# A change to a kernel

A Trainium2 kernel in Tile for eight cores. Each change is traced through the code before it is run; then its result is given, and at the end why.

## The inputs

From the reference program:

~~~python
kernel_name = 'mk_decoder_postln_d1_seqx_r8_d7e14a'
~~~

The reference program's inputs, by name, type and shape, before any split over the cores:

~~~text
x: bfloat16 [2, 512, 128]
ctx_1024: bfloat16 [2, 154, 128]
L0_attn_wq: bfloat16 [128, 128]
L0_attn_wk: bfloat16 [128, 128]
L0_attn_wv: bfloat16 [128, 128]
L0_attn_in_proj_w: bfloat16 [384, 128]
L0_attn_in_proj_b: bfloat16 [384]
L0_attn_out_w: bfloat16 [128, 128]
L0_attn_out_b: bfloat16 [128]
L0_xattn_Wq: bfloat16 [128, 128]
L0_xattn_bq: bfloat16 [128]
L0_xattn_Wk: bfloat16 [128, 128]
L0_xattn_bk: bfloat16 [128]
L0_xattn_Wv: bfloat16 [128, 128]
L0_xattn_bv: bfloat16 [128]
L0_xattn_Wo: bfloat16 [128, 128]
L0_xattn_bo: bfloat16 [128]
L0_ffn_wg: bfloat16 [8, 128]
L0_ffn_w1: bfloat16 [8, 256, 128]
L0_ffn_w3: bfloat16 [8, 256, 128]
L0_ffn_w2: bfloat16 [8, 128, 256]
~~~

## The kernel

This version passes the check below.

~~~python
import math
from contextlib import ExitStack
import numpy as np
import ml_dtypes
import concourse.bass as bass
import concourse.tile as tile
from concourse import mybir
from concourse.masks import make_identity
from concourse.kernels.custom_comms.mesh import tile_mesh_allgather_device
F32 = mybir.dt.float32
BF = mybir.dt.bfloat16
F16 = mybir.dt.float16
FR = mybir.dt.float32r
ACT = mybir.ActivationFunctionType
ALU = mybir.AluOpType
AX = mybir.AxisListType
S, D, H, HD, NK, E, I = 512, 128, 16, 8, 154, 8, 256
NR = NK - 128
C0 = 45.0
EARLY = 30.0
CX = 3.0
NEG = -1.0e30
ISQ8 = 1.0 / math.sqrt(8.0)
def input_shard_spec():
    return {"x": ("core_a", None, None), "ctx_1024": ("core_a", None, None)}
def _tables():
    th = (10000.0 ** (-2.0 * (np.arange(64) - 1.0) / 128)).astype(np.float32)
    ang = np.arange(S, dtype=np.float32)[None, :] * np.repeat(th, 2)[:, None]
    c = np.cos(ang).astype(np.float32)
    s = np.sin(ang).astype(np.float32)
    s[0::2] *= -1.0
    cs = np.concatenate([c[:, 0:128], s[:, 0:128], c[:, 128:], s[:, 128:]], 1)
    inv = (1.0 / 10000.0 ** (np.arange(0, 8, 2, dtype=np.float32) / 8)).astype(np.float32)
    def la(n):
        a = (10.0 * (np.arange(n, dtype=np.float32) / n))[:, None] * inv[None, :]
        a = a.astype(np.float32)
        co, si = np.cos(a), np.sin(a)
        ct = np.concatenate([co, co], 1).T
        st = np.concatenate([-si, si], 1).T
        return np.tile(ct, (16, 1)).astype(np.float32), np.tile(st, (16, 1)).astype(np.float32)
    cx, sx = la(S)
    ck, sk = la(NK)
    xk = np.concatenate([ck, sk], 1)
    own = np.zeros((4, 128, 640), np.float32)
    for r in range(4):
        own[r, :, 0:128] = c[:, r::4]
        own[r, :, 128:256] = s[:, r::4]
        own[r, :, 384:512] = cx[:, r::4] * ISQ8
        own[r, :, 512:640] = sx[:, r::4] * ISQ8
        k = np.arange(32)[:, None]
        p = np.arange(128)[None, :]
        m = np.where(p > 4 * k + r, NEG, 0.0)
        m0 = m.copy()
        m0[0] = np.where(p[0] > r, NEG, EARLY)
        mm = np.tile(np.concatenate([m0, m], 1), (4, 1)).astype(ml_dtypes.bfloat16)
        own[r, :, 256:384] = np.ascontiguousarray(mm).view(np.float32)
    cb = np.zeros((128, 388), np.float32)
    cb[:, 0:128] = np.eye(128)
    for h in range(4):
        cb[:, 128 + h] = (np.arange(128) // 8 % 4) == h
    cb[:, 132:260] = np.tile(np.eye(32), (4, 4))
    pm = np.arange(128).reshape(16, 2, 4)[:, ::-1].reshape(-1)
    cb[np.arange(128), 260 + pm] = 1.0
    return cs, own, xk, cb.astype(ml_dtypes.bfloat16)
def _selectors():
    t = np.zeros((128, 2, 171), np.float32)
    for l in range(2):
        for g in range(4):
            for c in range(9):
                t[32 * g + 9 * l + c, l, 27 + 36 * g + c] = 1.0
    return t.reshape(128, 342)
def _full_mask():
    t = 4 * np.arange(128)[None, :, None] + np.arange(4)[:, None, None]
    return np.where(np.arange(S)[None, None, :] > t, NEG, 0.0).astype(ml_dtypes.bfloat16)
def kernel(tc, ins, outs):
    nc = tc.nc
    out = outs[0]
    cs_np, own_np, xk_np, cb_np = _tables()
    cs_d = nc.inline_tensor(cs_np, name="cs_tab")
    own_d = nc.inline_tensor(own_np, name="own_tab")
    xk_d = nc.inline_tensor(xk_np, name="xk_tab")
    cb_d = nc.inline_tensor(cb_np, name="cb_tab")
    sl_d = nc.inline_tensor(_selectors(), name="sl_tab")
    mf_d = nc.inline_tensor(_full_mask(), name="mf_tab")
    groups = [list(range(8))]
    with tc.tile_pool(name="sb", bufs=1) as sb, \
         tc.tile_pool(name="ps", bufs=1, space=bass.MemoryType.PSUM) as ps, \
         ExitStack() as wide:
        banks = [wide.enter_context(tc.tile_pool(name="ps2", bufs=1, space=bass.MemoryType.PSUM)), 3]
        T = lambda shape, dt, name: sb.tile(shape, dt, name=name)
        def P(shape, dt, name, tag):
            if tag == "s":
                return banks[0].tile(shape, dt, name=name, tag=tag, bufs=banks[1])
            return ps.tile(shape, dt, name=name, tag=tag, bufs=1)
        EN = mybir.EngineType
        stack = ExitStack()
        stack.enter_context(tc.manual_schedule(engines={EN.PE, EN.Activation, EN.DVE, EN.Pool, EN.SP}))
        x = ins["x"][0]
        xT = T([128, 512], BF, "xT")
        wn = T([128, 3, 128], BF, "wn")
        win = T([128, 3, 128], BF, "win")
        cs0 = T([128, 2, 128], F32, "cs0")
        cs1 = T([128, 2, 384], F32, "cs1")
        own = T([128, 256], F32, "own")
        msk = T([128, 256], BF, "msk")
        idb_t = T([128, 128], BF, "idb_t")
        ownx = T([128, 256], F32, "ownx")
        cb = T([128, 388], BF, "cb")
        won = T([128, 128], BF, "won")
        wxn = T([128, 4, 128], BF, "wxn")
        bi = T([128, 3], BF, "bi")
        bx = T([128, 3], BF, "bx")
        ctx = T([128, 2, 128], BF, "ctx")
        xk = T([128, 2, NK], F32, "xk")
        rows = T([1, 2, 128], BF, "rows")
        wg = T([8, 128], BF, "wg")
        w1T = T([128, 2048], BF, "w1T")
        w3T = T([128, 2048], BF, "w3T")
        w2T = T([128, 2, 1024], BF, "w2T")
        warm = T([128, 512], BF, "warm")
        ctxT = T([128, 2, 128], BF, "ctxT")
        slt = T([128, 2, 171], FR, "slt")
        epsc = T([128, 1], F32, "epsc")
        xq = T([128, 128], BF, "xq")
        idr = T([128, 128], FR, "idr")
        c0 = T([128, 2], F32, "c0")
        onesr = T([1, 128], BF, "onesr")
        va = T([128, 4, 8, 32], FR, "va")
        pT = T([128, 4, 16, 128], FR, "pT")
        biF = T([128, 3], F32, "biF")
        sel = T([128, 4], F32, "sel")
        sel1 = T([128, 4], F32, "sel1")
        idf = T([128, 128], F32, "idf")
        idb = idb_t[:]
        itile = cb[:, 132:260]
        nc.vector.memset(warm[:], 0.0)
        nc.vector.memset(c0[:, 0:1], -C0)
        nc.vector.memset(epsc[:], 1e-5)
        rv = nc.vector.snap(nc.vector.partition_id() % 4)
        rg = nc.gpsimd.snap(nc.gpsimd.partition_id() % 4)
        nc.sync.dma_start(out=xT[:], in_=x, transpose=True)
        nc.sync.dma_start(out=cs0[:].rearrange("p a b -> p (a b)"), in_=cs_d[:, 0:256])
        nc.scalar.dma_start(out=wn[:, 1, :], in_=ins["L0_attn_wk"][:, :])
        nc.scalar.dma_start(out=wn[:, 0, :], in_=ins["L0_attn_wq"][:, :])
        nc.scalar.preload_act_table_set("natural_log_exp_and_others")
        nc.scalar.dma_start(out=win[:, 0:2, :], in_=ins["L0_attn_in_proj_w"][0:256, :].rearrange("(k p) d -> p k d", p=128))
        nc.scalar.dma_start(out=cb[:], in_=cb_d[:, :])
        nc.scalar.dma_start(out=cs1[:].rearrange("p a b -> p (a b)"), in_=cs_d[:, 256:1024])
        rs = nc.sync.snap(nc.sync.partition_id() % 4)
        nc.sync.dma_start(out=msk[:], in_=own_d[bass.ds(rs, 1), :, 256:384].rearrange("o p f -> (o p) f").bitcast(BF))
        nc.sync.dma_start(out=wn[:, 2, :], in_=ins["L0_attn_wv"][:, :])
        nc.sync.dma_start(out=win[:, 2, :], in_=ins["L0_attn_in_proj_w"][256:384, :])
        nc.vector.memset(c0[:, 1:2], -CX)
        nc.vector.memset(ctxT[:, 1, :], 0.0)
        nc.vector.memset(ctx[:, 1, :], 0.0)
        nc.gpsimd.dma_start(out=own[:], in_=own_d[bass.ds(rg, 1), :, 0:256].rearrange("o p f -> (o p) f"))
        make_identity(nc, idb)
        nc.gpsimd.dma_start(out=bi[:], in_=ins["L0_attn_in_proj_b"].rearrange("(k p) -> p k", p=128), allow_slow_non_contiguous=True)
        nc.gpsimd.memset(onesr[:], 1.0)
        nc.gpsimd.memset(va[:].rearrange("p a b c -> p (a b c)").bitcast(F32), 1.0)
        nc.gpsimd.tensor_scalar(out=sel[:], in0=cb[:, 128:132], scalar1=ISQ8, scalar2=None, op0=ALU.mult)
        nc.gpsimd.tensor_copy(biF[:], bi[:])
        def wload(k, n):
            nc.gpsimd.dma_start(out=wxn[:, k, :], in_=ins["L0_xattn_" + n][:, :])
        def bload(k, n):
            with nc.allow_non_contiguous_dma(reason="bias columns"):
                nc.gpsimd.dma_start(out=bx[:, k:k + 1], in_=ins["L0_xattn_" + n][:].unsqueeze(1))
        wload(1, "Wk")
        nc.gpsimd.dma_start(out=ctx[:, 0, :], in_=ins["ctx_1024"][0, 0:128, :])
        nc.gpsimd.dma_start(out=ctx[0:NR, 1, :], in_=ins["ctx_1024"][0, 128:NK, :])
        bload(1, "bk")
        bload(0, "bq")
        bload(2, "bv")
        nc.gpsimd.dma_start(out=xk[:].rearrange("p a b -> p (a b)"), in_=xk_d[:, :])
        nc.gpsimd.dma_start(out=won[:], in_=ins["L0_attn_out_w"][:, :])
        nc.gpsimd.dma_start(out=rows[:, 0, :], in_=ins["L0_attn_out_b"][:].unsqueeze(0))
        wload(0, "Wq")
        wload(2, "Wv")
        wload(3, "Wo")
        nc.gpsimd.dma_start(out=rows[:, 1, :], in_=ins["L0_xattn_bo"][:].unsqueeze(0))
        nc.gpsimd.dma_start(out=wg[:], in_=ins["L0_ffn_wg"][:, :])
        nc.gpsimd.tensor_copy(sel1[:], cb[:, 128:132])
        nc.gpsimd.tensor_copy(idf[:], idb)
        nc.gpsimd.tensor_copy(idr[:], idb)
        kxm = T([128, 4, 160], F16, "kxm")
        nc.gpsimd.memset(kxm[:, :, NK:160], 0.0)
        vx = T([128, 16, 9], F16, "vx")
        nc.gpsimd.memset(vx[:, :, 8:9], 1.0)
        vxr = T([128, 4, 4, 9], F16, "vxr")
        nc.gpsimd.memset(vxr[:], 0.0)
        for g in range(4):
            nc.gpsimd.memset(vxr[32 * g:32 * g + NR, :, g, 8:9], 1.0)
        pwm = P([128, 512], F32, "pwm", "o")
        def keepwarm(n, n2=256):
            for _ in range(n):
                nc.tensor.matmul(pwm[:, 0:n2], warm[:, 0:128], warm[:, 0:n2], start=True, stop=True)
        keepwarm(5, 512)
        wT = T([128, 2, 128], BF, "wT")
        pwk = P([128, 2, 1024], BF, "pwk", "s")
        pwq = P([128, 2, 512], F32, "pwq", "s")
        pwqb = pwq[:, 0, 0:64].bitcast(BF)
        nc.tensor.transpose(pwk[:, 0, 0:128], wn[:, 1, :], idb)
        nc.vector.tensor_copy(wT[:, 1, :], pwk[:, 0, 0:128])
        nc.tensor.transpose(pwqb, wn[:, 0, :], idb)
        nc.vector.tensor_copy(wT[:, 0, :], pwqb)
        keepwarm(1)
        nc.vector.tensor_copy(xq[:], xT[:].rearrange("p (i r) -> p r i", r=4)[:, bass.ds(rv, 1), :].rearrange("p o i -> p (o i)"))
        pu = P([128, 2, 512], F32, "pu_k", "s")
        nc.tensor.matmul(pu[:, 0, :], wT[:, 1, :], xT[:], start=True, stop=True)
        nc.tensor.matmul(pu[:, 1, 0:128], wT[:, 0, :], xq[:], start=True, stop=True)
        tk0 = T([128, 2, 128], F32, "tk0")
        tk1 = T([128, 2, 384], F32, "tk1")
        tq = T([128, 2, 128], F32, "tq")
        kT = T([128, 512], F32, "kT")
        wis = T([128, 2, 128], BF, "wis")
        wiq = T([128, 2, 128], F32, "wiq")
        wik = T([128, 2, 128], F32, "wik")
        wiv = T([128, 128], FR, "wiv")
        pwi = P([128, 4, 128], BF, "pwi", "m")
        nc.vector.tensor_copy(wis[:].rearrange("p k (i two) -> p (k i) two", two=2),
                              win[:, 0:2, :].rearrange("p k (i two) -> p (k i) two", two=2)[:, :, ::-1])
        keepwarm(1)
        for k, w in enumerate((win[:, 0, :], wis[:, 0, :], win[:, 1, :], wis[:, 1, :])):
            nc.tensor.transpose(pwi[:, k, :], w, idb)
        nc.scalar.copy(wiq[:], pwi[:, 0:2, :])
        nc.scalar.copy(wik[:], pwi[:, 2:4, :])
        for a in range(2):
            nc.vector.tensor_tensor(tq[:, a, :], pu[:, 1, 0:128], own[:, 128 * a:128 * a + 128], ALU.mult)
        for a in range(2):
            nc.vector.tensor_tensor(tk0[:, a, :], pu[:, 0, 0:128], cs0[:, a, :], ALU.mult)
        nc.vector.memset(ownx[:, 0:1], 0.0)
        nc.sync.dma_start(out=ownx[:], in_=own_d[bass.ds(rs, 1), :, 384:640].rearrange("o p f -> (o p) f"))
        nc.sync.dma_start(out=slt[:].rearrange("p a b -> p (a b)").bitcast(F32), in_=sl_d[:, :])
        nc.vector.memset(w1T[:, 0:1], 0.0)
        nc.sync.dma_start(out=w1T[:], in_=ins["L0_ffn_w1"].rearrange("e i h -> (e i) h"), transpose=True)
        nc.sync.dma_start(out=w3T[:], in_=ins["L0_ffn_w3"].rearrange("e i h -> (e i) h"), transpose=True)
        nc.sync.dma_start(out=w2T[:], in_=ins["L0_ffn_w2"].rearrange("e h i -> (e h) i"), transpose=True)
        keepwarm(2)
        pq = P([128, 128], F32, "pq", "o")
        for a in range(2):
            nc.tensor.matmul(pq[:], wiq[:, a, :], tq[:, a, :], start=(a == 0), stop=(a == 1))
        nc.tensor.transpose(pwk[:, 1, 0:128], wn[:, 2, :], idb)
        pk0 = pwq[:, 1, 0:128]
        for a in range(2):
            nc.tensor.matmul(pk0, wik[:, a, :], tk0[:, a, :], start=(a == 0), stop=(a == 1))
        qb = T([128, 4, 128], F32, "qb")
        nc.vector.scalar_tensor_tensor(out=qb[:], in0=pq[:].unsqueeze(1).to_broadcast([128, 4, 128]), scalar=biF[:, 0:1],
                                       in1=sel[:].unsqueeze(2).to_broadcast([128, 4, 128]), op0=ALU.add, op1=ALU.mult)
        wvT = T([128, 128], BF, "wvT")
        wvs = T([128, 128], BF, "wvs")
        nc.scalar.copy(wvT[:], pwk[:, 1, 0:128])
        nc.scalar.copy(wvs[:].rearrange("p (i two) -> p i two", two=2), pwk[:, 1, 0:128].rearrange("p (i two) -> p i two", two=2)[:, :, ::-1])
        nc.scalar.activation(kT[:, 0:128], pk0, ACT.Identity, bias=biF[:, 1:2], scale=1.0)
        for a in range(2):
            nc.vector.tensor_tensor(tk1[:, a, :], pu[:, 0, 128:512], cs1[:, a, :], ALU.mult)
        tv = T([128, 2, 512], F32, "tv")
        yv = T([128, 512], FR, "yv")
        puv = P([128, 512], F32, "puv", "m")
        nc.tensor.matmul(puv[:], wvT[:], xT[:], start=True, stop=True)
        pwv = P([128, 128], BF, "pwv", "o")
        nc.tensor.transpose(pwv[:], win[:, 2, :], idb)
        nc.scalar.copy(wiv[:], pwv[:])
        nc.vector.tensor_tensor(tv[:, 0, 0:128], puv[:, 0:128], cs0[:, 0, :], ALU.mult)
        nc.vector.tensor_tensor(tv[:, 0, 128:512], puv[:, 128:512], cs1[:, 0, :], ALU.mult)
        def scores(j, parts=(0, 1), pre=lambda pair: None, between=lambda: None):
            nq = 128 - 32 * j
            pair = {b: P([128, 2, 512], F32, f"st{j}{b}", "s") for b in parts}
            pre(pair)
            if j == 0:
                for _ in range(1):
                    nc.tensor.matmul(pair[0][:, 0, 0:256], warm[:, 0:128], warm[:, 0:256], start=True, stop=True, skip_group_check=True)
            for bs in (parts,):
                view = {2 * b + k: pair[b][:, k, 0:4 * nq].rearrange("p (h q) -> p h q", h=4) for b in bs for k in range(2)}
                for g, v in view.items():
                    nc.tensor.matmul(v, kT[32 * g:32 * g + 32, 128 * j:128 * j + 128],
                                     qb[32 * g:32 * g + 32, :, 32 * j:128], start=True, stop=False, skip_group_check=True)
                for g, v in view.items():
                    r0 = 32 * g
                    nc.tensor.matmul(v[:, :, 0:32],
                                     msk[r0:r0 + 32, (0 if j == 0 else 128):(128 if j == 0 else 256)],
                                     itile[r0:r0 + 32, :].rearrange("p (h q) -> p h q", h=4), start=False, stop=True, skip_group_check=True)
            for b in parts:
                if b == 1:
                    between()
                nc.scalar.activation(pT[:, j, 8 * b:8 * b + 8, 32 * j:128].rearrange("p (g h) q -> p g h q", g=2),
                                     pair[b][:, :, 0:4 * nq].rearrange("p g (h q) -> p g h q", h=4), ACT.Exp, bias=c0[:, 0:1], scale=1.0)
        def pvs(j, hfs=(0, 1)):
            for hf in hfs:
                for g in range(4):
                    nc.tensor.matmul(po[hf][32 * g:32 * g + 32, :, 32 * j:128], va[:, j, 2 * g + hf, :],
                                     pT[:, j, 4 * g + 2 * hf:4 * g + 2 * hf + 2, 32 * j:128],
                                     start=(j == 0), stop=(j == 3), skip_group_check=True)
        scores(0)
        pk1 = pu[:, 1, 128:256]
        pk2 = P([128, 256], F32, "pk2", "m")
        puvs = P([128, 512], F32, "puvs", "o")
        for a in range(2):
            nc.tensor.matmul(pk1, wik[:, a, :], tk1[:, a, 0:128], start=(a == 0), stop=(a == 1))
        nc.vector.tensor_scalar(out=kT[:, 128:256], in0=pk1, scalar1=biF[:, 1:2], scalar2=None, op0=ALU.add)
        nc.tensor.matmul(puvs[:], wvs[:], xT[:], start=True, stop=True)
        nc.vector.tensor_tensor(tv[:, 1, 0:128], puvs[:, 0:128], cs0[:, 1, :], ALU.mult)
        nc.vector.tensor_tensor(tv[:, 1, 128:512], puvs[:, 128:512], cs1[:, 1, :], ALU.mult)
        nc.vector.tensor_tensor(yv[:], tv[:, 0, :], tv[:, 1, :], ALU.subtract)
        nc.tensor.matmul(pk2[:], wik[:, 0, :], tk1[:, 0, 128:384], start=True, stop=False)
        scores(1)
        nc.tensor.matmul(pk2[:], wik[:, 1, :], tk1[:, 1, 128:384], start=False, stop=True)
        for a in range(2):
            nc.vector.tensor_scalar(out=kT[:, 256 + 128 * a:384 + 128 * a], in0=pk2[:, 128 * a:128 * a + 128], scalar1=biF[:, 1:2], scalar2=None, op0=ALU.add)
        pv = P([128, 4, 128], F32, "pv", "o")
        for j in range(4):
            nc.tensor.matmul(pv[:, j, :], yv[:, 128 * j:128 * j + 128], wiv[:], start=(j == 0), stop=(j == 3), skip_group_check=True)
        nc.vector.tensor_copy(va[:, :, :, 0:18].rearrange("p j b (l e) -> p (j b) l e", l=2)[:, :, :, 0:8],
                              pv[:].rearrange("p j (b l d) -> p (j b) l d", l=2, d=8))
        wkT = T([128, 2, 128], BF, "wkT")
        bxF = T([128, 5], F32, "bxF")
        k1 = T([128, 2, NK], F32, "k1")
        kx = T([128, NK], F32, "kx")
        ptc = []
        def ctx_transposes(pair):
            ptc.append(pair[1][:, 0, 256:448].bitcast(BF).rearrange("p (k n) -> p k n", k=3))
            nc.tensor.transpose(ptc[0][:, 1, :], ctx[:, 1, :], idb)
            nc.tensor.transpose(ptc[0][:, 2, :], wxn[:, 1, :], idb)
            nc.tensor.transpose(ptc[0][:, 0, :], ctx[:, 0, :], idb)
        def ctx_copies():
            nc.vector.tensor_copy(wkT[:, 0, :], ptc[0][:, 2, :])
            nc.vector.tensor_copy(wkT[:, 1, :].rearrange("p (h a b) -> p h a b", a=2, b=4),
                                  ptc[0][:, 2, :].rearrange("p (h a b) -> p h a b", a=2, b=4)[:, :, ::-1, :])
            nc.vector.tensor_copy(ctxT[:, 0, :], ptc[0][:, 0, :])
            nc.vector.tensor_copy(ctxT[:, 1, :].rearrange("p (g k) -> p g k", g=4)[:, :, 0:NR],
                                  ptc[0][:, 1, 0:NR].unsqueeze(1).to_broadcast([128, 4, NR]))
        scores(2, pre=ctx_transposes, between=ctx_copies)
        po = [P([128, 2, 128], F32, f"po{hf}", "om"[hf]) for hf in range(2)]
        pvs(0, (0,))
        scores(3)
        pvs(0, (1,))
        pvs(1)
        for f in range(2):
            pvs(2, (f,))
            pvs(3, (f,))
        oS = T([128, 4, 128], FR, "oS")
        for f in range(2):
            nc.scalar.copy(oS[:, 2 * f:2 * f + 2, :], po[f][:])
        wxT = T([128, 4, 128], BF, "wxT")
        wqs = T([128, 128], BF, "wqs")
        woF = T([128, 2, 128], FR, "woF")
        woT = T([128, 128], BF, "woT")
        wgF = T([128, 8], F32, "wgF")
        ppA = P([128, 2, 1024], BF, "ppA", "s")
        pwo = ppA[:, 0, 0:128]
        pwx = ppA[:, 1, 0:512].rearrange("p (k d) -> p k d", k=4)
        nc.tensor.transpose(pwo, won[:], idb)
        for k in (0, 2, 3):
            nc.tensor.transpose(pwx[:, k, :], wxn[:, k, :], idb)
        nc.tensor.transpose(ppA[:, 0, 384:392], wg[:], idb[0:8, 0:8])
        nc.scalar.copy(woT[:], pwo)
        nc.scalar.copy(woF[:, 0, :], pwo)
        nc.scalar.copy(wxT[:, 0, :], pwx[:, 0, :])
        nc.scalar.copy(wqs[:].rearrange("p (h a b) -> p h a b", a=2, b=4),
                       pwx[:, 0, :].rearrange("p (h a b) -> p h a b", a=2, b=4)[:, :, ::-1, :])
        def prep_c():
            nc.scalar.copy(wxT[:, 2:4, :], pwx[:, 2:4, :])
            nc.scalar.copy(wgF[:], ppA[:, 0, 384:392])
            nc.gpsimd.tensor_copy(woF[:, 1, :], wxT[:, 3, :])
        def prep_v():
            pvx = P([128, 2, 128], F32, "pvx", "m")
            for c in range(2):
                nc.tensor.matmul(pvx[:, c, :], ctxT[:, c, :], wxT[:, 2, :], start=(c == 0), stop=(c == 1), skip_group_check=True)
            nc.scalar.copy(vx[:, :, 0:8], pvx[:, 0, :].rearrange("p (h d) -> p h d", d=8))
            for g in range(4):
                nc.scalar.copy(vxr[32 * g:32 * g + NR, :, g, 0:8], pvx[32 * g:32 * g + NR, 1, 32 * g:32 * g + 32].rearrange("p (h d) -> p h d", d=8))
        def stats(z, name):
            st6 = T([128, 6], F32, "st6" + name)
            mv = T([128, 2], F32, "mv" + name)
            lv = T([128, 1], F32, "lv" + name)
            rs_ = T([128, 1], F32, "rs" + name)
            nc.vector.bn_stats(st6[:], z[:])
            nc.vector.bn_aggr(mv[:], st6[:])
            nc.scalar.activation(lv[:], mv[:, 1:2], ACT.Ln, bias=epsc[:], scale=1.0)
            nc.scalar.activation(rs_[:], lv[:], ACT.Exp, scale=-0.5)
            return mv, rs_
        def layernorm(z, name, odt, dst=None, between=lambda: None):
            mv, rs_ = stats(z, name)
            o = dst if dst is not None else T([128, 128], odt, "ln" + name)
            between()
            nc.vector.tensor_scalar(out=o[:], in0=z[:], scalar1=mv[:, 0:1], scalar2=rs_[:], op0=ALU.subtract, op1=ALU.mult)
            return o
        def normed(z, name):
            mv, rs_ = stats(z, name)
            xc = T([128, 128], FR, "xc" + name)
            dg = T([128, 128], FR, "dg" + name)
            nc.vector.tensor_scalar(out=xc[:], in0=z[:], scalar1=mv[:, 0:1], scalar2=None, op0=ALU.subtract)
            nc.vector.tensor_scalar(out=dg[:], in0=idf[:], scalar1=rs_[:], scalar2=None, op0=ALU.mult)
            return xc, dg, mv
        pwm = P([128, 512], F32, "pwm2", "o")
        pout = P([128, 16, 9], F32, "pout", "s")
        for f in range(2):
            for l in range(2):
                a = 27 - 18 * f - 9 * l
                nc.tensor.matmul(pout[:].rearrange("p h c -> p (h c)"), oS[:, 2 * f + l, :], slt[:, l, a:a + 144], start=(f == 0 and l == 0), stop=(f == 1 and l == 1))
        r1 = T([128, 16], F32, "r1")
        nc.vector.reciprocal(r1[:], pout[:, :, 8])
        o16 = T([128, 16, 8], FR, "o16")
        nc.vector.tensor_tensor(o16[:], pout[:, :, 0:8], r1[:].unsqueeze(2).to_broadcast([128, 16, 8]), ALU.mult)
        pz = P([128, 128], F32, "pz", "m")
        nc.tensor.matmul(pz[:], xq[:], idb, start=True, stop=False)
        nc.tensor.matmul(pz[:], onesr[:], rows[:, 0, :], start=False, stop=False)
        ppB = P([128, 512], F32, "ppB", "s")
        pkx = ppB[:, 0:320].rearrange("p (a n) -> p a n", a=2)
        for a in range(2):
            nc.tensor.matmul(pkx[:, a, :], wkT[:, a, :], ctxT[:].rearrange("p a b -> p (a b)")[:, 0:160], start=(a == 0), stop=False, skip_group_check=True)
        nc.tensor.matmul(ppB[:, 320:323], idb, bx[:], start=False, stop=False, skip_group_check=True)
        nc.tensor.matmul(ppB[:, 323:325], cb[:, 260:388], bx[:, 0:2], start=False, stop=True, skip_group_check=True)
        nc.vector.tensor_copy(bxF[:], ppB[:, 320:325])
        nc.vector.scalar_tensor_tensor(out=k1[:, 0, :], in0=pkx[:, 0, 0:NK], scalar=bxF[:, 1:1+1], in1=xk[:, 0, :], op0=ALU.add, op1=ALU.mult)
        keepwarm(2)
        pto1 = P([128, 128], FR, "pto1", "s")
        nc.tensor.transpose(pto1[:], o16[:].rearrange("p h d -> p (h d)"), idr[:])
        keepwarm(1)
        oT = T([128, 128], FR, "oT")
        nc.vector.tensor_copy(oT[:], pto1[:])
        nc.vector.scalar_tensor_tensor(out=k1[:, 1, :], in0=pkx[:, 1, 0:NK], scalar=bxF[:, 4:4+1], in1=xk[:, 1, :], op0=ALU.add, op1=ALU.mult)
        nc.vector.tensor_tensor(kx[:], k1[:, 0, :], k1[:, 1, :], ALU.add)
        nc.tensor.matmul(pz[:], bi[:, 2:3].to_broadcast([128, 128]), woT[:], start=False, stop=False)
        nc.tensor.matmul(pz[:], oT[:], woF[:, 0, :], start=False, stop=True)
        prep_c()
        for h in range(4):
            nc.gpsimd.tensor_scalar(out=kxm[:, h, 0:NK], in0=kx[:], scalar1=sel1[:, h:h + 1], scalar2=None, op0=ALU.mult)
        xc1, dg1, mv1 = normed(pz, "1")
        okm = T([128, 33], F32, "okm")
        gmin = T([1, 1], F32, "gmin")
        flag = T([1, 1], mybir.dt.int32, "flag")
        def in_range(r, n, lo, hi, nm, dst):
            ok = T([128, 2, n], F32, nm)
            hold = nc.gpsimd.tensor_scalar(out=ok[:, 0, :], in0=r, scalar1=lo, scalar2=None, op0=ALU.is_ge)
            nc.gpsimd.tensor_scalar(out=ok[:, 1, :], in0=r, scalar1=hi, scalar2=None, op0=ALU.is_le)
            nc.gpsimd.tensor_tensor(dst, ok[:, 0, :], ok[:, 1, :], ALU.mult)
            return hold
        in_range(r1[:], 16, 1e-36, 1e30, "okr", okm[:, 16:32])
        keepwarm(8)
        prep_v()
        keepwarm(2)
        pt1 = P([128, 128], F32, "pt1", "s")
        nc.tensor.matmul(pt1[:], xc1[:], dg1[:], start=True, stop=True)
        keepwarm(3)
        x1T = T([128, 128], F16, "x1T")
        nc.vector.tensor_copy(x1T[:], pt1[:])
        def cross_q(src, nm):
            pqx = P([128, 2, 128], F32, "pqx" + nm, "s")
            nc.tensor.matmul(pqx[:, 0, :], wxT[:, 0, :], src[:], start=True, stop=False, skip_group_check=True)
            nc.tensor.matmul(pqx[:, 1, :], wqs[:], src[:], start=False, stop=True, skip_group_check=True)
            q = T([128, 2, 128], F16, "qx" + nm)
            for a, b in ((0, 0), (1, 3)):
                nc.vector.scalar_tensor_tensor(out=q[:, a, :], in0=pqx[:, a, :], scalar=bxF[:, b:b + 1], in1=ownx[:, 128 * a:128 * a + 128], op0=ALU.add, op1=ALU.mult)
            return q
        qx = cross_q(x1T, "")
        keepwarm(3)
        px = T([128, 5, 4, 128], F16, "px")
        sx = [P([128, 2, 512], F32, f"sx{b}", "s") for b in range(3)]
        pox = sx[1][:, 1, 0:144].rearrange("p (h e) -> p h e", e=9)
        def xmain(g0, t):
            for a in range(2):
                for h in range(4):
                    for b in range(2):
                        r0 = 32 * (g0 + b)
                        nc.tensor.matmul(t[:, b, 128 * h:128 * h + 128], kxm[r0:r0 + 32, h, 0:128], qx[r0:r0 + 32, a, :], start=(a == 0 and h == 0), stop=(a == 1 and h == 3), skip_group_check=True)
        def xpv(g):
            for h in range(4):
                nc.tensor.matmul(pox[:, 4 * g + h, :], px[:, g, h, :], vx[:, 4 * g + h, :], start=(g == 0 and h == 0), stop=(g == 3 and h == 3), skip_group_check=True)
        def xexp(g0, ng, src):
            nc.scalar.activation(px[:, g0:g0 + ng, :, :].rearrange("p g h q -> p g (h q)"), src, ACT.Exp, bias=c0[:, 1:2], scale=1.0)
        xmain(0, sx[0])
        for a in range(2):
            for h in range(4):
                for gg in range(4):
                    nc.tensor.matmul(sx[1][32 * gg:32 * gg + 32, 0, 128 * h:128 * h + 128], kxm[32 * gg:32 * gg + 32, h, 128:160], qx[32 * gg:32 * gg + 32, a, :],
                                     start=(a == 0 and h == 0), stop=(a == 1 and h == 3), skip_group_check=True)
        keepwarm(1)
        xmain(2, sx[2])
        pz2 = P([128, 128], F32, "pz2", "m")
        nc.tensor.matmul(pz2[:], dg1[:], xc1[:], start=True, stop=False)
        nc.tensor.matmul(pz2[:], bx[:, 2:3].to_broadcast([128, 128]), wxT[:, 3, :], start=False, stop=False)
        nc.tensor.matmul(pz2[:], onesr[:], rows[:, 1, :], start=False, stop=False)
        xexp(0, 2, sx[0][:])
        xexp(4, 1, sx[1][:, 0:1, :])
        xexp(2, 2, sx[2][:])
        keepwarm(4)
        xpv(0)
        xpv(1)
        for h in range(4):
            nc.tensor.matmul(pox.rearrange("p (g h) e -> p h g e", g=4)[:, h, :, :], px[:, 4, h, :], vxr[:, h, :, :], start=False, stop=False, skip_group_check=True)
        xpv(2)
        xpv(3)
        keepwarm(4)
        rx = T([128, 16], F32, "rx")
        nc.vector.reciprocal(rx[:], pox[:, :, 8])
        ox = T([128, 16, 8], FR, "ox")
        nc.vector.tensor_tensor(ox[:], pox[:, :, 0:8], rx[:].unsqueeze(2).to_broadcast([128, 16, 8]), ALU.mult)
        pto = P([128, 128], FR, "pto", "s")
        nc.tensor.transpose(pto[:], ox[:].rearrange("p h d -> p (h d)"), idr[:])
        keepwarm(2)
        oxT = T([128, 128], FR, "oxT")
        nc.vector.tensor_copy(oxT[:], pto[:])
        nc.tensor.matmul(pz2[:], oxT[:], woF[:, 1, :], start=False, stop=True)
        keepwarm(9)
        xc2, dg2, _ = normed(pz2, "2")
        nc.scalar.preload_act_table(ACT.Silu)
        nc.gpsimd.tensor_scalar(out=okm[:, 32:33], in0=mv1[:, 1:2], scalar1=1e30, scalar2=None, op0=ALU.is_le)
        hold = in_range(rx[:], 16, 1.7e-5, 2e3, "okx", okm[:, 0:16])
        hold = hold.ins
        for n in (16, 8, 4):
            nc.gpsimd.tensor_tensor(okm[:, 0:n], okm[:, 0:n], okm[:, n:2 * n], ALU.mult)
        nc.gpsimd.tensor_tensor(okm[:, 0:4], okm[:, 0:4], okm[:, 32:33].to_broadcast([128, 4]), ALU.mult)
        nc.gpsimd.tensor_reduce(gmin[:], okm[:, 0:4], axis=AX.XYZWC, op=ALU.add)
        nc.gpsimd.tensor_scalar(out=flag[:], in0=gmin[:], scalar1=511.5, scalar2=None, op0=ALU.is_lt)
        def experts(transposed, direct, nm):
            pt2 = P([128, 128], F32, nm + "pt2", "m")
            transposed(pt2)
            x2Tb = T([128, 128], BF, nm + "x2Tb")
            nc.vector.tensor_copy(x2Tb[:], pt2[:])
            x2T = T([128, 128], F32, nm + "x2T")
            nc.vector.tensor_copy(x2T[:], pt2[:])
            ew = T([128, 8], F32, nm + "ew")
            ewa = T([128, 8], F32, nm + "ewa")
            ewb = T([128, 8], F32, nm + "ewb")
            m8 = T([128, 8], F32, nm + "m8")
            dd = T([128, 1], F32, nm + "dd")
            thh = T([128, 1], F32, nm + "thh")
            pl = P([128, 8], F32, nm + "pl", "m")
            hid, act = {}, {}
            def hidden(e0, k):
                h = P([128, 512], F32, f"{nm}hh{e0}{k}", "s")
                for c in range(4):
                    cc = 2 * e0 + c
                    nc.tensor.matmul(h[:, 128 * c:128 * c + 128], (w1T, w3T)[k][:, 128 * cc:128 * cc + 128], x2Tb[:], start=(c == 0), stop=(c == 3), skip_group_check=True)
                hid[e0, k] = h
            def silu(e0, c0_, n):
                sl = T([128, 128 * n], BF, f"{nm}sl{e0}{c0_}")
                nc.scalar.activation(sl[:], hid[e0, 0][:, 128 * c0_:128 * (c0_ + n)], ACT.Silu)
                return sl
            def gate(e0, c0_, n, sl):
                aa = T([128, 128 * n], BF, f"{nm}aa{e0}{c0_}")
                nc.vector.tensor_tensor(aa[:], hid[e0, 1][:, 128 * c0_:128 * (c0_ + n)], sl if n == 2 else sl[:], ALU.mult)
                return aa
            def down(e0, n, aa, tag):
                py = P([128, n, 128], F32, f"{nm}py{e0}", tag)
                for c in range(2 * n):
                    e = e0 + c // 2
                    nc.tensor.matmul(py[:, c // 2, :], aa[:, 128 * c:128 * c + 128], w2T[:, c % 2, 128 * e:128 * e + 128], start=(c == 0), stop=(c == 2 * n - 1), skip_group_check=True)
                return py
            def scaled(e, src, eng):
                se = T([128, 128], FR, f"{nm}se{e}")
                if eng is nc.scalar:
                    nc.scalar.mul(se[:], src, ew[:, e:e + 1])
                else:
                    nc.vector.tensor_scalar(out=se[:], in0=src, scalar1=ew[:, e:e + 1], scalar2=None, op0=ALU.mult)
                return se
            def add(se, last=False):
                nc.tensor.matmul(zacc[:], idr[:], se[:], start=False, stop=last)
            zacc = P([128, 128], F32, nm + "zacc", "o")
            hidden(0, 0)
            nc.tensor.matmul(pl[:], x2T[:], wgF[:], start=True, stop=True)
            hidden(2, 0)
            hidden(0, 1)
            hidden(4, 0)
            hidden(2, 1)
            nc.vector.max(m8[:], pl[:])
            nc.vector.tensor_tensor(dd[:], m8[:, 0:1], m8[:, 1:2], ALU.subtract)
            nc.vector.tensor_scalar(out=ewb[:], in0=pl[:], scalar1=m8[:, 1:2], scalar2=0.5, op0=ALU.is_ge, op1=ALU.mult)
            nc.vector.scalar_tensor_tensor(out=ewa[:], in0=pl[:], scalar=m8[:, 0:1], in1=ewb[:], op0=ALU.is_ge, op1=ALU.subtract)
            sl0 = silu(0, 0, 4)
            sl2 = silu(2, 0, 4)
            nc.scalar.activation(thh[:], dd[:], ACT.Tanh, scale=0.5)
            hidden(6, 0)
            hidden(4, 1)
            direct(zacc)
            sl4 = silu(4, 0, 4)
            sl6 = silu(6, 0, 4)
            aa0 = gate(0, 0, 4, sl0)
            nc.gpsimd.tensor_scalar(out=ewa[:], in0=ewa[:], scalar1=thh[:], scalar2=None, op0=ALU.mult)
            nc.gpsimd.tensor_tensor(ew[:], ewa[:], ewb[:], ALU.add)
            py0 = down(0, 2, aa0, "m")
            hidden(6, 1)
            aa2 = gate(2, 0, 4, sl2)
            aa4 = gate(4, 0, 4, sl4)
            s0 = [scaled(k, py0[:, k, :], nc.scalar) for k in range(2)]
            py2 = down(2, 2, aa2, "s")
            s2 = [scaled(2 + k, py2[:, k, :], nc.scalar) for k in range(2)]
            py4, py5 = [down(4 + k, 1, aa4[:, 256 * k:256 * k + 256], "s") for k in range(2)]
            s4 = [scaled(4, py4[:, 0, :], nc.scalar), scaled(5, py5[:, 0, :], nc.scalar)]
            if not nm:
                nc.scalar.preload_act_table_set("natural_log_exp_and_others")
            aa6 = gate(6, 0, 2, sl6[:, 0:256])
            aa7 = gate(6, 2, 2, sl6[:, 256:512])
            py6 = down(6, 1, aa6, "m")
            for se in s0:
                add(se)
            py7 = down(7, 1, aa7, "s")
            for se in s2 + s4:
                add(se)
            add(scaled(6, py6[:, 0, :], nc.vector))
            add(scaled(7, py7[:, 0, :], nc.vector), True)
            return zacc
        def transposed(t):
            nc.tensor.matmul(t[:], xc2[:], dg2[:], start=True, stop=True)
        def direct(t):
            nc.tensor.matmul(t[:], dg2[:], xc2[:], start=True, stop=False)
        wide.close()
        banks[:] = [wide.enter_context(tc.tile_pool(name="ps1", bufs=1, space=bass.MemoryType.PSUM)), 6]
        acc = experts(transposed, direct, "")
        mine = T([128, 128], BF, "mine")
        rflag = []
        layernorm(acc, "3", BF, mine, lambda: rflag.append(nc.values_load(flag[0:1, 0:1], min_val=0, max_val=1)))
        stack.close()
        tc.hold_ready_signals(groups, hold)
        every = T([128, 8, 128], BF, "every")
        def slow_path():
            mf = T([128, 512], BF, "mf")
            nc.sync.dma_start(out=mf[:], in_=mf_d[bass.ds(rs, 1), :, :].rearrange("o p f -> (o p) f"))
            o1 = T([128, 128], F32, "f_o1")
            nm = T([128, 1], F32, "f_nm")
            sm = T([128, 1], F32, "f_sm")
            rc = T([128, 1], F32, "f_rc")
            pe = T([128, 512], F32, "f_pe")
            pet = T([128, 4, 128], F32, "f_pet")
            def softmax(sc, n):
                nc.vector.tensor_reduce(nm[:], sc, axis=AX.X, op=ALU.max)
                nc.vector.tensor_scalar(out=nm[:], in0=nm[:], scalar1=-1.0, scalar2=None, op0=ALU.mult)
                nc.scalar.activation(pe[:, 0:n], sc, ACT.Exp, bias=nm[:], scale=1.0, accum_out=sm[:])
                nc.vector.reciprocal(rc[:], sm[:])
                nc.vector.tensor_scalar(out=pe[:, 0:n], in0=pe[:, 0:n], scalar1=rc[:], scalar2=None, op0=ALU.mult)
            for h in range(16):
                g, hh = h // 4, h % 4
                r0 = 32 * g
                sc = P([128, 512], F32, f"f_sc{h}", "s")
                nc.tensor.matmul(sc[:], qb[r0:r0 + 32, hh, :], kT[r0:r0 + 32, :], start=True, stop=False, skip_group_check=True)
                nc.tensor.matmul(sc[:], idb, mf[:], start=False, stop=True, skip_group_check=True)
                softmax(sc[:], 512)
                pt = P([128, 4, 128], F32, f"f_pt{h}", "s")
                for c in range(4):
                    nc.tensor.transpose(pt[:, c, :], pe[:, 128 * c:128 * c + 128], idf[:])
                nc.vector.tensor_copy(pet[:], pt[:])
                pov = P([128, 8], F32, f"f_po{h}", "m")
                for c in range(4):
                    nc.tensor.matmul(pov[:], pet[:, c, :], va[:, c, 2 * g + hh // 2, 9 * (hh % 2):9 * (hh % 2) + 8].bitcast(F32), start=(c == 0), stop=(c == 3))
                nc.vector.tensor_copy(o1[:, 8 * h:8 * h + 8], pov[:])
            def project(o, w, nm_, pre):
                pt = P([128, 128], F32, "f_t" + nm_, "s")
                nc.tensor.transpose(pt[:], o[:], idf[:])
                ot = T([128, 128], FR, "f_ot" + nm_)
                nc.vector.tensor_copy(ot[:], pt[:])
                z = P([128, 128], F32, "f_z" + nm_, "o")
                pre(z)
                nc.tensor.matmul(z[:], ot[:], w, start=False, stop=True)
                return layernorm(z, "f" + nm_, F32)
            def pre1(z):
                nc.tensor.matmul(z[:], bi[:, 2:3].to_broadcast([128, 128]), woT[:], start=True, stop=False)
                nc.tensor.matmul(z[:], onesr[:], rows[:, 0, :], start=False, stop=False)
                nc.tensor.matmul(z[:], xq[:], idb, start=False, stop=False)
            y1 = project(o1, woF[:, 0, :], "1", pre1)
            def pre2(z):
                nc.tensor.matmul(z[:], bx[:, 2:3].to_broadcast([128, 128]), wxT[:, 3, :], start=True, stop=False)
                nc.tensor.matmul(z[:], onesr[:], rows[:, 1, :], start=False, stop=False)
                nc.tensor.matmul(z[:], idf[:], y1[:], start=False, stop=False)
            pt1 = P([128, 128], F32, "f_pt1", "s")
            nc.tensor.transpose(pt1[:], y1[:], idf[:])
            y1T = T([128, 128], F16, "f_y1T")
            nc.vector.tensor_copy(y1T[:], pt1[:])
            fq = cross_q(y1T, "f")
            pvr = P([NR, 128], F32, "f_pvr", "m")
            nc.tensor.matmul(pvr[:], ctxT[:, 1, 0:NR], wxT[:, 2, :], start=True, stop=True)
            vr = T([NR, 128], F16, "f_vr")
            nc.vector.tensor_copy(vr[:], pvr[:])
            pex = T([128, 2, 128], F16, "f_pex")
            o2 = T([128, 128], F32, "f_o2")
            for h in range(16):
                g, hh = h // 4, h % 4
                r0 = 32 * g
                sc = P([128, NK], F32, f"f_sx{h}", "s")
                for a in range(2):
                    nc.tensor.matmul(sc[:], fq[r0:r0 + 32, a, :], kxm[r0:r0 + 32, hh, 0:NK], start=(a == 0), stop=(a == 1))
                softmax(sc[:], NK)
                pt = P([128, 2, 128], F32, f"f_px{h}", "s")
                nc.tensor.transpose(pt[:, 0, :], pe[:, 0:128], idf[:])
                nc.tensor.transpose(pt[0:NR, 1, :], pe[:, 128:NK], idf[:])
                nc.vector.tensor_copy(pex[:, 0, :], pt[:, 0, :])
                nc.vector.tensor_copy(pex[0:NR, 1, :], pt[0:NR, 1, :])
                pov = P([128, 8], F32, f"f_px_o{h}", "m")
                nc.tensor.matmul(pov[:], pex[:, 0, :], vx[:, h, 0:8], start=True, stop=False)
                nc.tensor.matmul(pov[:], pex[0:NR, 1, :], vr[:, 8 * h:8 * h + 8], start=False, stop=True)
                nc.vector.tensor_copy(o2[:, 8 * h:8 * h + 8], pov[:])
            y2 = project(o2, woF[:, 1, :], "2", pre2)
            layernorm(experts(lambda t: nc.tensor.transpose(t[:], y2[:], idf[:]),
                              lambda t: nc.tensor.matmul(t[:], idf[:], y2[:], start=True, stop=False), "f"), "f3", BF, mine)
        with tc.collective(replica_groups=groups, shared_outs=[every[:]], sems=1) as cc:
            (recv,) = cc.sems
            with tc.If(rflag[0] > 0, preferred_fallthrough_block=False):
                slow_path()
            cc.remote_dma_broadcast_einops(every[:], mine[:], remote_sem=recv, repeat="R p f -> S p R f")
            cc.wait_inc(recv, 16, acquire=[every[:]])
        nc.sync.dma_start(out=out.rearrange("b (i r) d -> i b r d", r=4), in_=every[:].rearrange("p (b r) d -> p b r d", b=2))
~~~

## The check

Each version is built for the chip and then run in the instruction-level simulator with its race detector on. The run must end, and the outputs must be finite and agree with the reference within bounds. A version can fail by a data race, a semaphore race, a deadlock, NaN or inf, wrong values, a read of memory that it has not written, or a refusal by the build. The simulator fills memory that was never written with NaN and refuses most reads of bytes that still belong to an earlier tile. Tile gives a tile its slot at its first write; tiles of one tag take their slots in the order in which the code first writes them, while other ready work may be reordered; a deadlock over slots is found when the kernel is built. The race detector takes semaphore waits and drains, with what follows from them, as order. Queue order serves between TensorE's matmuls and transposes, except in the row-tile case below; on another engine it does not order a compute instruction's write after an earlier compute instruction's read, whatever the distance. It also counts as data races, when nothing orders them, two engines on one PSUM bank and 32-partition quadrant, reads included; two matmuls from different row tiles of one tiling mode into one bank and quadrant; and two Pool instructions in which different Q7 cores both read or both write the same 16 partitions, the cores being counted from each operand's start partition. A wait on an engine's compute instruction covers its earlier compute instructions. Most reads of SBUF or PSUM bytes last written under another tensor's name are refused, padding included.

## Change 1, to the kernel above

~~~diff
--- before.py
+++ after.py
@@ -139,17 +139,17 @@
         rv = nc.vector.snap(nc.vector.partition_id() % 4)
         rg = nc.gpsimd.snap(nc.gpsimd.partition_id() % 4)
         nc.sync.dma_start(out=xT[:], in_=x, transpose=True)
+        nc.sync.dma_start(out=wn[:, 0, :], in_=ins["L0_attn_wq"][:, :])
         nc.sync.dma_start(out=cs0[:].rearrange("p a b -> p (a b)"), in_=cs_d[:, 0:256])
+        nc.sync.dma_start(out=wn[:, 2, :], in_=ins["L0_attn_wv"][:, :])
+        nc.sync.dma_start(out=win[:, 2, :], in_=ins["L0_attn_in_proj_w"][256:384, :])
+        nc.sync.dma_start(out=cs1[:].rearrange("p a b -> p (a b)"), in_=cs_d[:, 256:1024])
         nc.scalar.dma_start(out=wn[:, 1, :], in_=ins["L0_attn_wk"][:, :])
-        nc.scalar.dma_start(out=wn[:, 0, :], in_=ins["L0_attn_wq"][:, :])
+        nc.scalar.dma_start(out=win[:, 0:2, :], in_=ins["L0_attn_in_proj_w"][0:256, :].rearrange("(k p) d -> p k d", p=128))
         nc.scalar.preload_act_table_set("natural_log_exp_and_others")
-        nc.scalar.dma_start(out=win[:, 0:2, :], in_=ins["L0_attn_in_proj_w"][0:256, :].rearrange("(k p) d -> p k d", p=128))
         nc.scalar.dma_start(out=cb[:], in_=cb_d[:, :])
-        nc.scalar.dma_start(out=cs1[:].rearrange("p a b -> p (a b)"), in_=cs_d[:, 256:1024])
         rs = nc.sync.snap(nc.sync.partition_id() % 4)
         nc.sync.dma_start(out=msk[:], in_=own_d[bass.ds(rs, 1), :, 256:384].rearrange("o p f -> (o p) f").bitcast(BF))
-        nc.sync.dma_start(out=wn[:, 2, :], in_=ins["L0_attn_wv"][:, :])
-        nc.sync.dma_start(out=win[:, 2, :], in_=ins["L0_attn_in_proj_w"][256:384, :])
         nc.vector.memset(c0[:, 1:2], -CX)
         nc.vector.memset(ctxT[:, 1, :], 0.0)
         nc.vector.memset(ctx[:, 1, :], 0.0)
@@ -201,10 +201,13 @@
         pwqb = pwq[:, 0, 0:64].bitcast(BF)
         nc.tensor.transpose(pwk[:, 0, 0:128], wn[:, 1, :], idb)
         nc.vector.tensor_copy(wT[:, 1, :], pwk[:, 0, 0:128])
+        keepwarm(3)
         nc.tensor.transpose(pwqb, wn[:, 0, :], idb)
+        nc.vector.tensor_copy(xq[:], xT[:].rearrange("p (i r) -> p r i", r=4)[:, bass.ds(rv, 1), :].rearrange("p o i -> p (o i)"))
+        wis = T([128, 2, 128], BF, "wis")
+        nc.vector.tensor_copy(wis[:].rearrange("p k (i two) -> p (k i) two", two=2),
+                              win[:, 0:2, :].rearrange("p k (i two) -> p (k i) two", two=2)[:, :, ::-1])
         nc.vector.tensor_copy(wT[:, 0, :], pwqb)
-        keepwarm(1)
-        nc.vector.tensor_copy(xq[:], xT[:].rearrange("p (i r) -> p r i", r=4)[:, bass.ds(rv, 1), :].rearrange("p o i -> p (o i)"))
         pu = P([128, 2, 512], F32, "pu_k", "s")
         nc.tensor.matmul(pu[:, 0, :], wT[:, 1, :], xT[:], start=True, stop=True)
         nc.tensor.matmul(pu[:, 1, 0:128], wT[:, 0, :], xq[:], start=True, stop=True)
@@ -212,18 +215,19 @@
         tk1 = T([128, 2, 384], F32, "tk1")
         tq = T([128, 2, 128], F32, "tq")
         kT = T([128, 512], F32, "kT")
-        wis = T([128, 2, 128], BF, "wis")
         wiq = T([128, 2, 128], F32, "wiq")
         wik = T([128, 2, 128], F32, "wik")
         wiv = T([128, 128], FR, "wiv")
         pwi = P([128, 4, 128], BF, "pwi", "m")
-        nc.vector.tensor_copy(wis[:].rearrange("p k (i two) -> p (k i) two", two=2),
-                              win[:, 0:2, :].rearrange("p k (i two) -> p (k i) two", two=2)[:, :, ::-1])
-        keepwarm(1)
         for k, w in enumerate((win[:, 0, :], wis[:, 0, :], win[:, 1, :], wis[:, 1, :])):
             nc.tensor.transpose(pwi[:, k, :], w, idb)
+        nc.tensor.transpose(pwk[:, 1, 0:128], wn[:, 2, :], idb)
         nc.scalar.copy(wiq[:], pwi[:, 0:2, :])
         nc.scalar.copy(wik[:], pwi[:, 2:4, :])
+        wvT = T([128, 128], BF, "wvT")
+        wvs = T([128, 128], BF, "wvs")
+        nc.scalar.copy(wvT[:], pwk[:, 1, 0:128])
+        nc.scalar.copy(wvs[:].rearrange("p (i two) -> p i two", two=2), pwk[:, 1, 0:128].rearrange("p (i two) -> p i two", two=2)[:, :, ::-1])
         for a in range(2):
             nc.vector.tensor_tensor(tq[:, a, :], pu[:, 1, 0:128], own[:, 128 * a:128 * a + 128], ALU.mult)
         for a in range(2):
@@ -235,21 +239,16 @@
         nc.sync.dma_start(out=w1T[:], in_=ins["L0_ffn_w1"].rearrange("e i h -> (e i) h"), transpose=True)
         nc.sync.dma_start(out=w3T[:], in_=ins["L0_ffn_w3"].rearrange("e i h -> (e i) h"), transpose=True)
         nc.sync.dma_start(out=w2T[:], in_=ins["L0_ffn_w2"].rearrange("e h i -> (e h) i"), transpose=True)
-        keepwarm(2)
+        keepwarm(1)
         pq = P([128, 128], F32, "pq", "o")
         for a in range(2):
             nc.tensor.matmul(pq[:], wiq[:, a, :], tq[:, a, :], start=(a == 0), stop=(a == 1))
-        nc.tensor.transpose(pwk[:, 1, 0:128], wn[:, 2, :], idb)
         pk0 = pwq[:, 1, 0:128]
         for a in range(2):
             nc.tensor.matmul(pk0, wik[:, a, :], tk0[:, a, :], start=(a == 0), stop=(a == 1))
         qb = T([128, 4, 128], F32, "qb")
         nc.vector.scalar_tensor_tensor(out=qb[:], in0=pq[:].unsqueeze(1).to_broadcast([128, 4, 128]), scalar=biF[:, 0:1],
                                        in1=sel[:].unsqueeze(2).to_broadcast([128, 4, 128]), op0=ALU.add, op1=ALU.mult)
-        wvT = T([128, 128], BF, "wvT")
-        wvs = T([128, 128], BF, "wvs")
-        nc.scalar.copy(wvT[:], pwk[:, 1, 0:128])
-        nc.scalar.copy(wvs[:].rearrange("p (i two) -> p i two", two=2), pwk[:, 1, 0:128].rearrange("p (i two) -> p i two", two=2)[:, :, ::-1])
         nc.scalar.activation(kT[:, 0:128], pk0, ACT.Identity, bias=biF[:, 1:2], scale=1.0)
         for a in range(2):
             nc.vector.tensor_tensor(tk1[:, a, :], pu[:, 0, 128:512], cs1[:, a, :], ALU.mult)
@@ -266,9 +265,6 @@
             nq = 128 - 32 * j
             pair = {b: P([128, 2, 512], F32, f"st{j}{b}", "s") for b in parts}
             pre(pair)
-            if j == 0:
-                for _ in range(1):
-                    nc.tensor.matmul(pair[0][:, 0, 0:256], warm[:, 0:128], warm[:, 0:256], start=True, stop=True, skip_group_check=True)
             for bs in (parts,):
                 view = {2 * b + k: pair[b][:, k, 0:4 * nq].rearrange("p (h q) -> p h q", h=4) for b in bs for k in range(2)}
                 for g, v in view.items():
~~~

### Trace

1. Hunks in order.
 - SP queue: `wn[:, 0, :]`, `wn[:, 2, :]`, `win[:, 2, :]` and `cs1` now load ahead of `rs` and `msk`. The ACT queue keeps `wn[:, 1, :]`, `win[:, 0:2, :]` and `cb`, with the table preload behind two loads.
 - PE gets `keepwarm(3)` before the `pwqb` transpose. On DVE, `xq` and `wis` move before the `wT[:, 0, :]` copy, and a `keepwarm(1)` goes.
 - The old `wis` site and another `keepwarm(1)` go. The `pwk[:, 1, 0:128]` transpose and the `wvT`/`wvs` copies move up.
 - `keepwarm(2)` becomes `keepwarm(1)`, and the old transpose and copy sites go.
 - In `scores`, the warm matmul into `pair[0][:, 0, 0:256]` goes.

2. Loads: is every slice still written once, before its reader? `wn` slices 1, 0, 2 have one DMA each, and `win` has 0:2 and 2. `cs0`, `cs1`, `cb`, `msk` and `xT` have one each. Each stands before its reader in program order, so Tile records the dependence and waits on the DMA. The Trainium skill says one queue does not order two DMAs; none of the moved ones reads another's output, so nothing rests on queue order. All moved loads are plain and same-dtype, as they were, hence legal from SP or ACT.

3. Could the SP queue block itself under `manual_schedule`? SP now runs xT, wn0, cs0, wn2, win2, cs1, rs, msk, ownx, slt, w1T, w3T, w2T. The first with a wait on compute is `ownx`, behind `nc.vector.memset(ownx[:, 0:1], 0.0)`, which follows `tk0` on DVE. `tk0` needs cs0 and pu; pu needs xT, wn0 and wn1. All of those SP loads are ahead of ownx. No cycle.

4. Transposing DMAs: xT is still first and w1T, w3T, w2T last, all on SP. No second transposing stream appears.

5. DVE order is now wT1, xq, wis, wT0, tq, tk0. `wis` waits for `win[:, 0:2, :]`, an ACT-queue load that waits for nothing on DVE. `xq` waits for xT and uses `rv`, snapped earlier. wT0 waits for the `pwqb` transpose, which needs wn0 and `idb`. PE does not need wT0 before that transpose. `wis = T(...)` moves above its first write and its old allocation is deleted, so the name is allocated once.

6. PE order: wT1's transpose, three warm matmuls, the `pwqb` transpose, two pu matmuls, four pwi transposes, the pwk bank 1 transpose, one warm, then pq. Does the early pwk transpose close a loop with ACT? ACT runs wiq, wik, wvT, wvs, then kT. wvT needs the transpose, which needs only wn2 and idb. pq needs wiq and tq, both from earlier PE work. No loop. kT needs pk0, which PE issues after pq without waiting for qb.

7. PSUM: "s" has three slots of two banks, the two single tags one bank each: 6 + 2 = 8. First writes in "s" stay pwk, pwq, pu, then st00, st01. The pwk tile's two banks hold `pwk[:, 0, ...]` (DVE reader) and `pwk[:, 1, ...]` (ACT reader), so the moved transpose shares no bank with the wT1 copy. In "o", every keepwarm into `pwm` precedes pq's first write; the next keepwarm comes after `pwm2`. In "m", puv follows the wiq and wik reads of pwi.

8. Does st00 need the removed warm matmul? For j = 0, nq = 128, and g = 0 writes `pair[0][:, 0, 0:512]` with start=True, g = 1 bank 1; st01 likewise. Exp reads 512 columns per bank, all written. First-write order stays st00 (g = 0) then st01 (g = 2). Without the warm matmul, g = 0's matmul itself takes the slot and waits for the wT1 copy and wvs. st01 waits for wT0 and the kT copy of pk0, both already upstream of it.

9. Does the removal expose two row tiles in one bank? Bank of g takes the row tile at 32g for scores and the same r0 for the mask, so one row tile per bank. Before that the bank held full-height transposes or pk0, whose readers finished first. Later, j = 1..3 never had the warm matmul.

10. Accumulation bits: the moved transpose is alone in pwk bank 1, and st00's start=True clears each bank it enters. pk1 in pu bank 1 is unchanged: its start clears bits, not the tq source data. The second mask matmul still adds where start=True set bits.

11. Weighing: no space growth, no lost writer, no cycle. The riskiest access is the early `pwk[:, 1, 0:128]` transpose with its ACT copies; it closes on `nc.tensor.transpose(pwk[:, 1, 0:128], wn[:, 2, :], idb)` preceding `nc.scalar.copy(wvT[:], ...)` and depending only on loads and the identity. The forecast is a pass.

Verdict before the run: it passes the check (chance of passing: 92 in 100).

### Result

The version passed the check.

## Why change 1 passed

A near version read memory that it had not written, or went out of bounds:

~~~text
concourse.bass_interp.WorkerFailure: Worker process crashed during simulation: 1 (exit code 1), 2 (exit code 1), 3 (exit code 1), 4 (exit code 1), 5 (exit code 1), 6 (exit code 1), 7 (exit code 1), 8 (exit code 1)
Worker 1 raised RuntimeError: Attempt to read data for psum tensor pwk_207 (id: 2) accessed memory that's uninitialized
(The other workers' errors are in this exception's `raised`, and on stderr.)
~~~

From that version to this one:

~~~diff
--- before.py
+++ after.py
@@ -222,4 +222,5 @@
         for k, w in enumerate((win[:, 0, :], wis[:, 0, :], win[:, 1, :], wis[:, 1, :])):
             nc.tensor.transpose(pwi[:, k, :], w, idb)
+        nc.tensor.transpose(pwk[:, 1, 0:128], wn[:, 2, :], idb)
         nc.scalar.copy(wiq[:], pwi[:, 0:2, :])
         nc.scalar.copy(wik[:], pwi[:, 2:4, :])
@@ -239,6 +240,5 @@
         nc.sync.dma_start(out=w3T[:], in_=ins["L0_ffn_w3"].rearrange("e i h -> (e i) h"), transpose=True)
         nc.sync.dma_start(out=w2T[:], in_=ins["L0_ffn_w2"].rearrange("e h i -> (e h) i"), transpose=True)
-        nc.tensor.transpose(pwk[:, 1, 0:128], wn[:, 2, :], idb)
-        keepwarm(2)
+        keepwarm(1)
         pq = P([128, 128], F32, "pq", "o")
         for a in range(2):
@@ -266,7 +266,4 @@
             pair = {b: P([128, 2, 512], F32, f"st{j}{b}", "s") for b in parts}
             pre(pair)
-            if j == 0:
-                for _ in range(1):
-                    nc.tensor.matmul(pair[0][:, 0, 0:256], warm[:, 0:128], warm[:, 0:256], start=True, stop=True, skip_group_check=True)
             for bs in (parts,):
                 view = {2 * b + k: pair[b][:, k, 0:4 * nq].rearrange("p (h q) -> p h q", h=4) for b in bs for k in range(2)}
~~~

The easiest place to break was the read of `pwk[:, 1, 0:128]`. The change moves `nc.scalar.copy(wvT[:], pwk[:, 1, 0:128])` and the `wvs` copy up to directly behind the `wiq` and `wik` copies. The bank is written only by `nc.tensor.transpose(pwk[:, 1, 0:128], wn[:, 2, :], idb)`. In the passing version that transpose stands right after the `pwi` loop, ahead of both copies, so Tile sees read after write and makes ACT wait.

The near version kept the transpose below the w2T load, after the two copies already moved up. Tile takes dependences in code order, so the copies had no writer to wait for, and the transpose was instead a later write held behind those reads. On every schedule the copies read bytes nobody had written. The message names `pwk_207` as "uninitialized", not the pair of accesses. The reader is the `wvT` copy, which ACT runs just before the `wvs` copy of the same columns; the only reader of `pwk` besides these two, the `wT[:, 1, :]` copy, follows its own transpose in both versions.

The rule comes from the check and the message: memory must be written before it is read. The code supplies the order. In the kernel before the change the transpose also preceded the copies, which stood after `qb`.

The trace in hindsight. Steps 6 and 11 decided it: step 6 traces the moved transpose to its ACT copies, and step 11 names the line that precedes them. That is the very order the near version lacked. The pass settles the queue and slot doubts of steps 3, 6 and 7 in the simulator: the build found no deadlock, and the removed warm matmul was not needed by st00. It says nothing about timing on the chip, which is not run. No step rested on left-out lines.

To carry over. When reads of a PSUM tile are moved earlier in a Tile kernel, check that the instruction writing those exact columns has moved above them too, because Tile makes a read wait for a writer only if that writer stands before it in the code.
